# A change to a kernel

A Trainium2 kernel in raw Bass. Each change is traced through the code before it is run; then its result is given, and at the end why.

## The inputs

From the reference program:

~~~python
kernel_name = 'mk_conv_attn_hybrid_d2_conv_nchw128_a54a5c'
~~~

The reference program's inputs, by name, type and shape:

~~~text
x: float32 [8, 128, 64, 64]
L0_conv_pos_proj_w: float32 [128, 128]
L0_conv_local_w: float32 [128, 1, 3, 3]
L0_conv_W_in: float32 [4, 128, 648]
L0_conv_conv_w: float32 [4, 4, 384]
L0_conv_A_log: float32 [4, 8]
L0_conv_dt_bias: float32 [4, 8]
L0_conv_Dp: float32 [4, 8]
L0_conv_norm_w: float32 [4, 256]
L0_conv_W_out: float32 [4, 256, 128]
L0_conv_se_w1: float32 [5, 2]
L0_conv_se_b1: float32 [2]
L0_conv_se_w2: float32 [2, 5]
L0_conv_se_b2: float32 [5]
L0_conv_proj_w: float32 [128, 640]
L0_conv_gn_gamma: float32 [128]
L0_conv_gn_beta: float32 [128]
L1_attn_Wq: float32 [128, 128]
L1_attn_bq: float32 [128]
L1_attn_Wk: float32 [128, 128]
L1_attn_bk: float32 [128]
L1_attn_Wv: float32 [128, 128]
L1_attn_bv: float32 [128]
L1_ffn_router_w: float32 [128, 8]
L1_ffn_router_b: float32 [8]
L1_ffn_expert_w: float32 [8, 128, 128]
L1_ffn_expert_b: float32 [8, 128]
~~~

## The kernel

This version passes the check below. Parts that the changes do not touch are left out, as marked.

~~~python
from contextlib import ExitStack
import numpy as np
import concourse.bass as bass
from concourse import mybir
F32 = mybir.dt.float32
BF16 = mybir.dt.bfloat16
ALU = mybir.AluOpType
ACT = mybir.ActivationFunctionType
AX = mybir.AxisListType
P = 128
NB = 8
HW = 64
L = HW * HW
NBR = 4
DIN, DS, NH, HD = 256, 64, 8, 32
TAPS = 4
XT = 3
Q = 128
UT = 2 * Q
ROWS = UT // HW
NG = L // UT
BG = 2
BU = BG * NBR
ROWF = HW + 6
HEAD = 4
NE = 8
TT = 512
# ... lines 28 to 33 stand in the diff
LOG1P = [0.9999999991556807, -0.499999794913725, 0.33332497543045325, -0.24986496454167328, 0.19885820254416264,
         -0.16087622903223123, 0.12377995638908859, -0.0818804061299571, 0.041006571120306035,
         -0.013187825375511738, 0.0019866963583891365]
def hybrid_kernel(nc, a):
    with ExitStack() as ctx:
        def sb(name, shape, dt=F32):
            return ctx.enter_context(nc.sbuf_tensor(name, shape, dt))
        def sem(name):
            return ctx.enter_context(nc.semaphore(name))
        ident = sb("ident", [P, P])
        upto = sb("upto", [P, P])
        after = sb("after", [P, P])
# ... lines 46 to 49 left out
        sel = sb("sel", [96, 32], BF16)
        ident_b = sb("ident_b", [P, P], BF16)
        never = sb("never", [P, P], BF16)
        nsel = sb("nsel", [96, 32], BF16)
        small = sb("small", [P, 256])
        w_in = sb("w_in", [P, NBR, 648])
        conv_w = sb("conv_w", [P, NBR, XT, TAPS])
# ... lines 57 to 73 left out
        def par(name):
            return small[:, at[name][0]:at[name][1]]
# ... lines 76 to 80 left out
        pre = [sb(f"pre{i}", [P, XT, 3 + UT]) for i in range(2)]
# ... lines 82 to 84 left out
        xbc = [arena[:, i * XT * UT:(i + 1) * XT * UT].rearrange("c (t n) -> c t n", t=XT) for i in range(2, 4)]
        bt = [arena[:, 3072 + i * UT:3072 + (i + 1) * UT] for i in range(2)]
        xtok = [sb(f"xtok{i}", [P, XT, P]) for i in range(2)]
        ebuf = sb("ebuf", [P, NH, P])
        gm = [sb(f"gm{i}", [P, P]) for i in range(2)]
        mix = [sb(f"mix{i}", [P, NH, P]) for i in range(2)]
        xd = [sb(f"xd{i}", [P, 2, DIN]) for i in range(2)]
        dx = [sb(f"dx{i}", [P, DIN]) for i in range(2)]
        state = [sb(f"state{i}", [P, 2, DIN]) for i in range(NBR)]
        hd = [arena[:, 3584 + i * UT:3584 + (i + 1) * UT] for i in range(2)]
# ... lines 95 to 97 left out
        y4 = [sb(f"y4{i}", [P, 2, DIN]) for i in range(2)]
# ... lines 99 to 101 left out
        rs = sb("rs", [P, 2])
        mhalf = sb("mhalf", [P, 2])
        epsy = sb("epsy", [P, 2])
        tz = sb("tz", [P, 2, DIN])
        zg = [sb(f"zg{i}", [P, 2, DIN]) for i in range(2)]
        y5 = sb("y5", [P, 2, DIN])
# ... lines 108 to 112 left out
        ec = [sb(f"ec{i}", [P, 3, GC]) for i in range(2)]
        wd = [sb(f"wd{i}", [P, 2 * NBR, 2, NH]) for i in range(2)]
        cum = [sb(f"cum{i}", [96, UT], BF16) for i in range(2)]
# ... lines 116 to 134 left out
        C = slice(DS, P)
# ... lines 136 to 138 left out
        pz = bank("pz")
        pd = bank("pd", 2)
        py = bank("py")
        pt = bank("pt")
# ... lines 143 to 151 left out
        poly_step, part_step, past_kept, tap_step, y1_ready, y3_ready = (sem(n) for n in
# ... lines 153 to 155 left out
        se_ready, gn_step, group_mm, group_rsqrt, affine_ready, gelu_ready = (sem(n) for n in
            ("se_ready", "gn_step", "group_mm", "group_rsqrt", "affine_ready", "gelu_ready"))
        x1_ready, kv_step, logits_mm, logits_step, gate_step, gates_exp = (sem(n) for n in
            ("x1_ready", "kv_step", "logits_mm", "logits_step", "gate_step", "gates_exp"))
        gates_ready, gates_turned, gates_copied = (sem(n) for n in
# ... lines 161 to 168 stand in the diff
            ("mean_mm", "var_mm", "kv_mm", "q_mm", "expert_mm", "comb_mm"))
        dt_exp, cum_exp, pre_copied, conv_tanh_ready, bt_ready, xtok_ready = (sem(n) for n in
            ("dt_exp", "cum_exp", "pre_copied", "conv_tanh_ready", "bt_ready", "xtok_ready"))
        gm_ready, ebuf_ready, squared, tz_ready, yts_ready, branch_copied = (sem(n) for n in
# ... lines 173 to 184 stand in the diff
            for guard in guards:
                eng.sem_inc(guard, HEAD)
# ... lines 187 to 229 left out
        def _(pool):
# ... lines 231 to 237 left out
            def stage(b, g, i, p):
                pieces = scan_rows(i, ust[p][i][:].rearrange("c (r s) -> c r s", r=ROWS))
                for k, (rows, dst) in enumerate(pieces):
                    ins = pool.tensor_copy(dst, order(i, interior, g)[:, rows, :])
                ins.then_inc(staged, 1)
            with pool.Fori(0, NB) as b:
                pool.wait_ge(xp_ready, b + 1)
                pool.tensor_tensor(sv[:], epsy[:], epsy[:], ALU.mult).then_inc(image_begun, 1)
                for i in range(NBR):
# ... lines 247 to 251 left out
                    ins.then_inc(staged, 1)
                pool.wait_ge(cum_exp, HEAD + b * (NG + 1) + 1)
                pool.tensor_tensor(wd[0][:, :, 1, :], ec[0][:, 1, :].rearrange("c (u h) -> c u h", h=NH),
                                       wd[0][:, :, 0, :], ALU.mult).then_inc(wd_ready, 1)
# ... lines 256 to 261 stand in the diff
                    pool.wait_ge(y5_ready, HEAD + n - 1)
                    pool.tensor_tensor(y4[k % 2][:, j, :], y3[:], zg[k % 2][:, j, :], ALU.mult).then_inc(y4_ready, 1)
                def norm_factor(n):
                    pool.wait_ge(squared, HEAD + 2 * n + 2)
                    pool.wait_ge(y5_ready, HEAD + n)
                    pool.tensor_tensor(sv[:], ss[:], epsy[:], ALU.add).then_inc(sv_ready, 1)
                    pool.wait_ge(sv_ready, n + 1)
# ... lines 269 to 309 stand in the diff
                pool.tensor_tensor(gst[:, 8:9], gst[:, 7:8], mhalf[:, 0:1], ALU.pow).then_inc(group_rsqrt, 1)
# ... lines 311 to 317 stand in the diff
            mm(pyt[:, 0:HW], pos_w[DS:P, :], pos_t[DS:P, :], start=True, stop=True).then_inc(pos_mm, 1)
            pe.wait_ge(selectors_made, 1)
            def project_steps(p):
                for j in range(2):
                    for i in range(NBR):
                        o = XS + (j * NBR + i) * NH
# ... lines 324 to 326 left out
            def sum_decays(p):
                for q, w in enumerate((upto, after, ones)):
                    mm(px[:, XS + GC * (q + 1):XS + GC * (q + 2)], w[:], lna[:], start=True, stop=True,
                       skip_group_check=True)
                for j in range(2):
                    rows = lna3[:, j, :]
                    ins = mm(px[0:96, 2 * UT + j * Q:2 * UT + (j + 1) * Q], rows, upto[:], start=True, stop=True,
                             skip_group_check=True)
                ins.then_inc(cum_mm, 1)
            def project_x(i, p):
                for t in range(XT):
                    ins = mm(px[:, t * UT:(t + 1) * UT], w_in[:, i, DIN + t * P:DIN + (t + 1) * P], ust[p][i][:],
                             start=True, stop=True, skip_group_check=True)
                ins.then_inc(x_mm, 1)
            with pe.Fori(0, NB) as b:
                pe.wait_ge(xp_ready, b + 1)
                pe.wait_ge(staged, HEAD + (b * (NG + 1) + 1) * NBR)
                project_steps(0)
                pe.wait_ge(lna_ready, HEAD + b * (NG + 1) + 1)
                sum_decays(0)
# ... lines 347 to 383 stand in the diff
                        if j == 0:
                            pe.wait_ge(pre_copied, HEAD + x + k + 2)
                        mm(px[C, XS:XS + DIN], xtok[j][:, 2, 0:DS], xd[j][:, 1, :], start=True, stop=True,
# ... lines 387 to 395 stand in the diff
                        mm(py[:, DIN:2 * DIN], xbc[k % 2][C, 2, j * Q:(j + 1) * Q], state[k % NBR][C, j, :],
                               start=True, stop=True, skip_group_check=True).then_inc(y_mm, 1)
# ... lines 398 to 412 left out
                    def project_out(i, n, last):
                        pe.wait_ge(yts_ready, HEAD + n + 1)
                        pe.wait_ge(zg_ready, HEAD + (n + 1 if last else n + 2))
                        for t in range(2):
                            ins = mm(pz[:, 0:UT], w_out[:, i, t, :], yts[:, t, :], start=(t == 0), stop=(t == 1),
                                     skip_group_check=True)
                        ins.then_inc(out_mm, 1)
# ... lines 420 to 459 stand in the diff
                pe.wait_ge(sums_dve, b * 2 + 2)
                mm(pt[:, 0:5], ones[:], sums[:, 0:5], start=True, stop=True).then_inc(desc_mm, 1)
# ... lines 462 to 508 left out
                for s in range(L // P):
                    ins = mm(pz[:, s * NE:(s + 1) * NE], brf[1][:, s * P:(s + 1) * P], router[:], start=True, stop=True,
                             skip_group_check=True)
# ... lines 512 to 520 left out
                with pe.Fori(0, L // (2 * P)) as s2:
# ... lines 522 to 530 left out
                    for h in range(2):
# ... lines 532 to 536 left out
                        for x_ in range(NE):
                            ins = mm(o, mix[h][:, x_, :], ident[:], start=False, stop=(x_ == NE - 1))
                        ins.then_inc(comb_mm, 1)
        @block.scalar
        def _(act):
# ... lines 542 to 548 stand in the diff
            af(never[:], after[:], ACT.Copy, scale=NEVER)
            af(nsel[:], selbase[:], ACT.Copy, scale=-1.0).then_inc(selectors_made, 1)
            af(par("A"), par("A"), ACT.Exp).then_inc(a_step, 1)
            def step_sizes(q):
                act.wait_ge(dtx_ready, HEAD + q + 1)
                act.wait_ge(lna_ready, HEAD + q)
                af(dte[:, 0, :], dtx[:], ACT.Relu)
                af(dte[:, 1, :], dtx[:], ACT.Abs).then_inc(abs_ready, 1)
                act.wait_ge(abs_ready, q + 1)
                af(dte[:, 2, :], dte[:, 1, :], ACT.Exp, scale=-1.0).then_inc(dt_exp, 1)
            def decay_factors(q, p):
# ... lines 560 to 567 stand in the diff
                af(o[:, :, 3:3 + UT], px[:, 0:XS].rearrange("c (t n) -> c t n", t=XT), ACT.Copy).then_inc(pre_copied, 1)
                act.wait_ge(pre_copied, HEAD + xn + 1)
                af(past[i][:], o[:, :, UT:UT + 3], ACT.Copy).then_inc(past_kept, 1)
            def conv_tanh(k, xn):
                act.wait_ge(acc_ready, HEAD + xn + 1)
                act.wait_ge(xbc_ready, HEAD + xn)
                af(th[:], acc[k % 2], ACT.Tanh).then_inc(conv_tanh_ready, 1)
            def copy_b(k, xn):
                act.wait_ge(xbc_ready, HEAD + xn + 1)
                af(bt[k % 2][C, :], xbc[k % 2][0:DS, 2, :], ACT.Copy).then_inc(bt_ready, 1)
            with act.Fori(0, NB) as b:
# ... lines 579 to 605 stand in the diff
                        act.wait_ge(squared, HEAD + m)
                        af(sqj[:], y4[k % 2][:, j, :], ACT.Square, scale=DIN ** -0.5, accum_out=ss[:, j:j + 1]).then_inc(squared, 1)
                    def copy_turned(n):
                        act.wait_ge(yt_mm, HEAD + n + 1)
                        act.wait_ge(out_mm, HEAD + n)
                        af(yts[:].rearrange("c t n -> c (t n)"), pyt[:], ACT.Copy).then_inc(yts_ready, 1)
                    def store_branch(i, n, g):
                        act.wait_ge(out_mm, HEAD + n + 1)
                        pieces = scan_rows(i, pz[:, 0:UT].rearrange("c (r s) -> c r s", r=ROWS))
# ... lines 615 to 649 stand in the diff
                act.wait_ge(local_ready, b + 1)
                af(brf[4], brf[4], ACT.Gelu_apprx_tanh, accum_out=sums[:, 0:1]).then_inc(sums_act, 1)
                for i in range(2):
                    af(brf[i], brf[i], ACT.Copy, accum_out=sums[:, i + 1:i + 2]).then_inc(sums_act, 1)
# ... lines 654 to 707 left out
                with act.Fori(0, L // (2 * P)) as s2:
                    e = act.snap(b * (L // P) + s2 * 2)
                    for h in range(2):
                        act.wait_ge(expert_mm, HEAD + e + h - 1)
                        af(xst[h], brf[1][:, bass.ds(s2 * (2 * P) + h * P, P)], ACT.Copy).then_inc(xst_ready, 1)
        @block.vector
# ... lines 714 to 720 stand in the diff
            dve.wait_ge(weights_in, 16 * len(loads))
            dve.wait_ge(pos_mm, 1)
            v.tensor_scalar(conv_w[:], conv_w[:], 0.5, None, ALU.mult)
# ... lines 724 to 732 left out
            def step_bias(q):
                dve.wait_ge(dt_mm, HEAD + q + 1)
                dve.wait_ge(dt_exp, HEAD + q)
                v.tensor_tensor(dtx[:].rearrange("c (j n) -> c j n", j=2),
                                    px[:, XS:XS + GC].rearrange("c (j n) -> c j n", j=2),
                                    par("dtb").unsqueeze(1).broadcast_to([P, 2, NBR * NH]), ALU.add).then_inc(dtx_ready, 1)
# ... lines 739 to 761 left out
            def split_sums(q, p):
                src = px[0:96, 2 * UT:3 * UT]
                base = q * 5
# ... lines 765 to 767 left out
                v.tensor_tensor(cr[:], src, cum[p][:], ALU.subtract).then_inc(part_step, 1)
                dve.wait_ge(part_step, base + 2)
                v.tensor_copy(cum[p][32:64, :], cr[32:64, :]).then_inc(part_step, 1)
                v.tensor_copy(cum[p][64:96, :], cr[64:96, :]).then_inc(part_step, 1)
                dve.wait_ge(part_step, base + 4)
# ... lines 773 to 794 stand in the diff
                dve.wait_ge(bt_ready, HEAD + xn - 1)
                v.scalar_tensor_tensor(xbc[k % 2].rearrange("c t n -> c (t n)"),
                                           th[:].rearrange("c t n -> c (t n)"), 1.0,
                                           acc[k % 2].rearrange("c t n -> c (t n)"), ALU.add, ALU.mult).then_inc(xbc_ready, 1)
            with dve.Fori(0, NB) as b:
# ... lines 800 to 803 left out
                v.tensor_tensor(interior[:, 0:HW, 0:HW], br[0][:], pos[:, 0, :].unsqueeze(2).broadcast_to([P, HW, HW]),
                                    ALU.add).then_inc(row_added, 1)
                dve.wait_ge(row_added, b + 1)
                v.tensor_tensor(interior[:, 0:HW, 0:HW], interior[:, 0:HW, 0:HW],
                                    pos[:, 1, :].unsqueeze(1).broadcast_to([P, HW, HW]), ALU.add).then_inc(xp_ready, 1)
# ... lines 809 to 822 stand in the diff
                        v.tensor_tensor(
                            xd[j][:].rearrange("c q (h d) -> c q h d", h=NH),
# ... lines 825 to 833 stand in the diff
                    def update_state(i, j, m):
                        dve.wait_ge(state_mm, HEAD + m + 1)
                        dve.wait_ge(hd_ready, HEAD + m + 1)
                        v.tensor_tensor(state[i][C, 1 - j, :], hd[j][C, :], px[C, XS:XS + DIN], ALU.add).then_inc(state_ready, 1)
                    def add_outputs(k, j, m):
                        p, i = k // NBR, k % NBR
                        ji = j * NBR + i
                        dve.wait_ge(y_mm, HEAD + m + 1)
                        dve.wait_ge(y2_ready, HEAD + m)
                        v.tensor_tensor(y1[:].rearrange("c (h d) -> c h d", h=NH),
                                            py[:, DIN:2 * DIN].rearrange("c (h d) -> c h d", h=NH),
                                            ec[p][:, 0, ji * NH:(ji + 1) * NH].unsqueeze(2).broadcast_to([P, NH, HD]),
                                            ALU.mult).then_inc(y1_ready, 1)
                        dve.wait_ge(y1_ready, m + 1)
                        dve.wait_ge(y3_ready, m)
                        v.tensor_tensor(y2[:], y1[:], py[:, 0:DIN], ALU.add).then_inc(y2_ready, 1)
# ... lines 850 to 890 stand in the diff
                    dve.wait_ge(local_step, b * 8 + r)
                    dy, dx_ = r // 3, r % 3
                    ins = v.scalar_tensor_tensor(br[4], xp[:, dy:dy + HW, dx_:dx_ + HW], local_w[:, r:r + 1], br[4],
                                                 ALU.mult, ALU.add)
# ... lines 895 to 1052 left out
def kernel(**inputs):
# ... lines 1054 to 1056 left out
    pre = "L0_conv_"
    w = {k: np.ascontiguousarray(v) for k, v in inputs.items()}
    half = P // 2
# ... lines 1060 to 1098 left out
~~~

## The check

Each version is built for the chip and then run in the instruction-level simulator with its race detector on. The run must end, and the outputs must be finite and agree with the reference within bounds. A version can fail by a data race, a semaphore race, a deadlock, NaN or inf, wrong values, a read of memory that it has not written, or a refusal by the build. The simulator fills memory that was never written with NaN and refuses most reads of bytes that still belong to an earlier tile.

## Change 1, to the kernel above

~~~diff
--- before.py
+++ after.py
@@ -28,6 +28,8 @@
 NT = L // TT
 NEVER = -1e30
 LN_EPS, GN_EPS = 1e-5, 1e-5
+CONVS = NG * NBR + 1
+AHEAD = 2 * NG * NBR + 1
 GC = 2 * NBR * NH
 SE_STEPS, GN_STEPS, GATE_STEPS = 7, 5, 19
 TROW = TT // HW
@@ -161,8 +163,8 @@
             ("gates_ready", "gates_turned", "gates_copied"))
         staged, wd_ready, dx_ready, hd_ready, y4_ready, rs_ready = (sem(n) for n in
             ("staged", "wd_ready", "dx_ready", "hd_ready", "y4_ready", "rs_ready"))
-        dt_mm, cum_mm, x_mm, turn_mm, pairs_mm, decay_mm = (sem(n) for n in
-            ("dt_mm", "cum_mm", "x_mm", "turn_mm", "pairs_mm", "decay_mm"))
+        dt_mm, cum_mm, x_mm, pairs_mm, decay_mm = (sem(n) for n in
+            ("dt_mm", "cum_mm", "x_mm", "pairs_mm", "decay_mm"))
         y_mm, state_mm, z_mm, yt_mm, out_mm, proj_mm = (sem(n) for n in
             ("y_mm", "state_mm", "z_mm", "yt_mm", "out_mm", "proj_mm"))
         mean_mm, var_mm, kv_mm, q_mm, expert_mm, comb_mm = (sem(n) for n in
@@ -173,12 +175,12 @@
             ("gm_ready", "ebuf_ready", "squared", "tz_ready", "yts_ready", "branch_copied"))
         proj_copied, squares_ready, rstd_ready, k_ready, q_ready, xst_ready = (sem(n) for n in
             ("proj_copied", "squares_ready", "rstd_ready", "k_ready", "q_ready", "xst_ready"))
-        ln_ready, = (sem(n) for n in
-            ("ln_ready",))
+        ln_ready, y5_ready = (sem(n) for n in
+            ("ln_ready", "y5_ready"))
         dtx_ready, lna_ready, cum_ready, acc_ready, xbc_ready, mix_ready = (sem(n) for n in
             ("dtx_ready", "lna_ready", "cum_ready", "acc_ready", "xbc_ready", "mix_ready"))
-        xd_ready, state_ready, y2_ready, zg_ready, y5_ready, fused_ready = (sem(n) for n in
-            ("xd_ready", "state_ready", "y2_ready", "zg_ready", "y5_ready", "fused_ready"))
+        xd_ready, state_ready, y2_ready, zg_ready, fused_ready = (sem(n) for n in
+            ("xd_ready", "state_ready", "y2_ready", "zg_ready", "fused_ready"))
         centered, normed, kv_summed, x2_ready, weighed, out_ready = (sem(n) for n in
             ("centered", "normed", "kv_summed", "x2_ready", "weighed", "out_ready"))
         def head_start(eng, guards):
@@ -256,6 +258,7 @@
                 def y34(n, m, j, k):
                     pool.wait_ge(y2_ready, HEAD + m + 1)
                     pool.wait_ge(y4_ready, HEAD + m)
+                    pool.wait_ge(dx_ready, HEAD + m + 1)
                     pool.tensor_tensor(y3[:], y2[:], dx[j][:], ALU.add).then_inc(y3_ready, 1)
                     pool.wait_ge(y3_ready, m + 1)
                     pool.wait_ge(zg_ready, HEAD + n + 1)
@@ -269,41 +272,48 @@
                     pool.tensor_tensor(rs[:], sv[:], mhalf[:], ALU.pow).then_inc(rs_ready, 1)
                 with pool.Fori(0, NG // BG) as gg:
                     u, c = pool.snap(b * (NG * NBR) + gg * BU), pool.snap(b * (NG * NBR * 2) + gg * 2 * BU)
+                    a_ = pool.snap(b * AHEAD + gg * 2 * BU)
                     g17, g2 = pool.snap(b * (NG + 1) + gg * BG), pool.snap(gg * BG)
+                    def skip_term(j, m, t):
+                        pool.wait_ge(xtok_ready, HEAD + t + 1)
+                        pool.wait_ge(y4_ready, HEAD + m - 1)
+                        pool.tensor_tensor(
+                            dx[j][:].rearrange("c (h d) -> c h d", h=NH),
+                            xtok[j][:, 0:2, :].rearrange("c a (h d) -> c (a h) d", d=HD),
+                            par("Dp")[:, i * NH:(i + 1) * NH].unsqueeze(2).broadcast_to([P, NH, HD]),
+                            ALU.mult).then_inc(dx_ready, 1)
+                    def decay_state(j, m):
+                        pool.wait_ge(cum_exp, HEAD + g17 + p + 1)
+                        pool.wait_ge(state_ready, HEAD + (m - 1 if j == 0 else m))
+                        dec = ec[p][:, 2, (j * NBR + i) * NH:(j * NBR + i + 1) * NH]
+                        pool.tensor_tensor(
+                            hd[j].rearrange("c (h d) -> c h d", h=NH),
+                            state[i][:, j, :].rearrange("c (h d) -> c h d", h=NH),
+                            dec.unsqueeze(2).broadcast_to([P, NH, HD]), ALU.mult).then_inc(hd_ready, 1)
                     for k in range(BU):
                         i, p = k % NBR, k // NBR
                         n, m = u + k, c + 2 * k
-                        for j in range(2):
-                            pool.wait_ge(xtok_ready, HEAD + m + j + 1)
-                            pool.wait_ge(y4_ready, HEAD + m + j - 1)
+                        if i == 3:
+                            pool.wait_ge(cum_exp, HEAD + g17 + p + 2)
+                            pool.wait_ge(xd_ready, HEAD + m - 6)
+                            w = 1 - p
                             pool.tensor_tensor(
-                                dx[j][:].rearrange("c (h d) -> c h d", h=NH),
-                                xtok[j][:, 0:2, :].rearrange("c a (h d) -> c (a h) d", d=HD),
-                                par("Dp")[:, i * NH:(i + 1) * NH].unsqueeze(2).broadcast_to([P, NH, HD]), ALU.mult).then_inc(dx_ready, 1)
-                            if j == 0 and k > 0:
-                                y34(n - 1, m - 1, 1, k - 1)
-                                norm_factor(n - 1)
-                            pool.wait_ge(cum_exp, HEAD + g17 + p + 1)
-                            pool.wait_ge(state_ready, HEAD + (m - 1 if j == 0 else m + 1))
-                            if j == 0 and i < 2:
-                                pool.wait_ge(z_mm, HEAD + b * (NG * NBR) + (g2 + p + 1) * NBR + 2 * i + 1 - 7)
-                            dec = ec[p][:, 2, (j * NBR + i) * NH:(j * NBR + i + 1) * NH]
-                            pool.tensor_tensor(
-                                hd[j].rearrange("c (h d) -> c h d", h=NH),
-                                state[i][:, j, :].rearrange("c (h d) -> c h d", h=NH),
-                                dec.unsqueeze(2).broadcast_to([P, NH, HD]), ALU.mult).then_inc(hd_ready, 1)
-                            if j == 0 and i < 2:
-                                for q in (2 * i, 2 * i + 1):
-                                    stage(b, g2 + p + 1, q, 1 - p)
-                            if j == 0 and i == 3:
-                                pool.wait_ge(cum_exp, HEAD + g17 + p + 2)
-                                pool.wait_ge(xd_ready, HEAD + m - 2)
-                                w = 1 - p
-                                pool.tensor_tensor(
-                                    wd[w][:, :, 1, :], ec[w][:, 1, :].rearrange("c (u h) -> c u h", h=NH),
-                                    wd[w][:, :, 0, :], ALU.mult).then_inc(wd_ready, 1)
-                            if j == 1:
-                                y34(n, m, 0, k)
+                                wd[w][:, :, 1, :], ec[w][:, 1, :].rearrange("c (u h) -> c u h", h=NH),
+                                wd[w][:, :, 0, :], ALU.mult).then_inc(wd_ready, 1)
+                        decay_state(0, m)
+                        if k > 0:
+                            y34(n - 1, m - 1, 1, k - 1)
+                        skip_term(0, m, a_ + 2 * k)
+                        if k > 0:
+                            norm_factor(n - 1)
+                        if i == 0:
+                            pool.wait_ge(z_mm, HEAD + n)
+                        skip_term(1, m + 1, a_ + 2 * k + 1)
+                        if i == 0:
+                            for q in range(NBR):
+                                stage(b, g2 + p + 1, q, 1 - p)
+                        decay_state(1, m + 1)
+                        y34(n, m, 0, k)
                     y34(u + BU - 1, c + 2 * BU - 1, 1, BU - 1)
                     norm_factor(u + BU - 1)
                 pool.wait_ge(gn_step, b * GN_STEPS + 4)
@@ -311,7 +321,7 @@
         @block.tensor
         def _(pe):
             mm = nc.tensor.matmul
-            head_start(pe, (dt_mm, cum_mm, x_mm, turn_mm, pairs_mm, decay_mm, y_mm, state_mm, z_mm, yt_mm, out_mm,
+            head_start(pe, (dt_mm, cum_mm, x_mm, pairs_mm, decay_mm, y_mm, state_mm, z_mm, yt_mm, out_mm,
                             proj_mm, mean_mm, var_mm, kv_mm, q_mm, expert_mm, comb_mm))
             pe.wait_ge(weights_in, 16 * len(loads))
             mm(pt[:, 0:HW], pos_w[0:DS, :], pos_t[0:DS, :], start=True, stop=True)
@@ -347,37 +357,40 @@
                 pe.wait_ge(cum_exp, HEAD + b * (NG + 1) + 1)
                 pe.wait_ge(cum_ready, HEAD + b * (NG + 1) + 1)
                 project_x(0, 0)
+                def decays(k, j, g, q):
+                    p, i = k // NBR % 2, k % NBR
+                    pe.wait_ge(cum_ready, HEAD + g + k // NBR + 1)
+                    pe.wait_ge(ebuf_ready, HEAD + q)
+                    part = cum[p][:, j * Q:(j + 1) * Q]
+                    for half in range(2):
+                        r = i * NH + half * 4
+                        mm(pd[:, half * 512:(half + 1) * 512], ident_b[:], never[:].unsqueeze(1).broadcast_to([P, 4, P]),
+                           start=True, stop=False, skip_group_check=True)
+                        mm(pd[:, half * 512:(half + 1) * 512], part, nsel[:, r:r + 4].unsqueeze(2).broadcast_to([96, 4, P]),
+                           start=False, stop=False, skip_group_check=True)
+                        for h in range(4):
+                            ins = mm(pd[:, half * 512 + h * Q:half * 512 + (h + 1) * Q],
+                                     sel[:, r + h:r + h + 1].broadcast_to([96, P]), part,
+                                     start=False, stop=(h == 3), skip_group_check=True)
+                    ins.then_inc(decay_mm, 1)
+                def turn_and_pair(k, j, v_, q):
+                    pe.wait_ge(xbc_ready, HEAD + v_ + k + 1)
+                    pe.wait_ge(xtok_ready, HEAD + q)
+                    pe.wait_ge(gm_ready, HEAD + q)
+                    for t in range(XT):
+                        nc.tensor.transpose(pt[:, t * P:(t + 1) * P], xbc[k % 2][:, t, j * Q:(j + 1) * Q], ident[:])
+                    pe.wait_ge(bt_ready, HEAD + v_ + k + 1)
+                    mm(pt[:, XT * P:XT * P + P], bt[k % 2][C, j * Q:(j + 1) * Q],
+                       xbc[k % 2][C, 2, j * Q:(j + 1) * Q], start=True, stop=True,
+                       skip_group_check=True).then_inc(pairs_mm, 1)
+                decays(0, 0, b * (NG + 1), b * AHEAD)
+                pe.wait_ge(pre_copied, HEAD + b * CONVS + 1)
+                project_x(1, 0)
+                turn_and_pair(0, 0, b * CONVS, b * AHEAD)
                 with pe.Fori(0, NG // BG) as gg:
                     u, c = pe.snap(b * (NG * NBR) + gg * BU), pe.snap(b * (NG * NBR * 2) + gg * 2 * BU)
-                    x, g17 = pe.snap(b * (NG * NBR + 1) + gg * BU), pe.snap(b * (NG + 1) + gg * BG)
-                    us = pe.snap(b * ((NG + 1) * NBR) + gg * BU)
-                    def turn(k, j, m):
-                        pe.wait_ge(xbc_ready, HEAD + x + k + 1)
-                        pe.wait_ge(gm_ready, HEAD + m)
-                        pe.wait_ge(xtok_ready, HEAD + m)
-                        for t in range(XT):
-                            ins = nc.tensor.transpose(pt[:, t * P:(t + 1) * P], xbc[k % 2][:, t, j * Q:(j + 1) * Q], ident[:])
-                        ins.then_inc(turn_mm, 1)
-                    def decays(k, j, m):
-                        p, i = k // NBR, k % NBR
-                        pe.wait_ge(cum_ready, HEAD + g17 + p + 1)
-                        pe.wait_ge(ebuf_ready, HEAD + m)
-                        part = cum[p][:, j * Q:(j + 1) * Q]
-                        for half in range(2):
-                            r = i * NH + half * 4
-                            mm(pd[:, half * 512:(half + 1) * 512], ident_b[:], never[:].unsqueeze(1).broadcast_to([P, 4, P]),
-                               start=True, stop=False, skip_group_check=True)
-                            mm(pd[:, half * 512:(half + 1) * 512], part, nsel[:, r:r + 4].unsqueeze(2).broadcast_to([96, 4, P]),
-                               start=False, stop=False, skip_group_check=True)
-                            for h in range(4):
-                                ins = mm(pd[:, half * 512 + h * Q:half * 512 + (h + 1) * Q], sel[:, r + h:r + h + 1].broadcast_to([96, P]), part,
-                                         start=False, stop=(h == 3), skip_group_check=True)
-                        ins.then_inc(decay_mm, 1)
-                    def pairs(k, j, m):
-                        pe.wait_ge(bt_ready, HEAD + x + k + 1)
-                        pe.wait_ge(xtok_ready, HEAD + m + 1)
-                        mm(pt[:, XT * P:XT * P + P], bt[k % 2][C, j * Q:(j + 1) * Q],
-                               xbc[k % 2][C, 2, j * Q:(j + 1) * Q], start=True, stop=True, skip_group_check=True).then_inc(pairs_mm, 1)
+                    x, g17 = pe.snap(b * CONVS + gg * BU), pe.snap(b * (NG + 1) + gg * BG)
+                    us, a_ = pe.snap(b * ((NG + 1) * NBR) + gg * BU), pe.snap(b * AHEAD + gg * 2 * BU)
                     def add_state(k, j, m):
                         pe.wait_ge(xd_ready, HEAD + m + 1)
                         pe.wait_ge(state_ready, HEAD + m)
@@ -387,9 +400,9 @@
                                skip_group_check=True).then_inc(state_mm, 1)
                     def outputs(k, j, m):
                         pe.wait_ge(mix_ready, HEAD + m + 1)
+                        pe.wait_ge(xd_ready, HEAD + m + 1)
                         pe.wait_ge(y2_ready, HEAD + m)
-                        if j == 1:
-                            pe.wait_ge(state_ready, HEAD + m)
+                        pe.wait_ge(state_ready, HEAD + m)
                         for h in range(NH):
                             mm(py[:, h * HD:(h + 1) * HD], mix[j][:, h, :], xd[j][:, 0, h * HD:(h + 1) * HD],
                                start=True, stop=True, skip_group_check=True)
@@ -420,40 +433,38 @@
                     for k in range(BU):
                         n, m = u + k, c + 2 * k
                         p, i = k // NBR, k % NBR
-                        if i == 2:
+                        decays(k, 1, g17, a_ + 2 * k + 1)
+                        turn_and_pair(k, 1, x, a_ + 2 * k + 1)
+                        if i == 1:
                             pe.wait_ge(staged, HEAD + us + NBR * (p + 2))
-                            pe.wait_ge(pre_copied, HEAD + x + k + 1)
+                            pe.wait_ge(pre_copied, HEAD + x + k + 2)
                             pe.wait_ge(state_ready, HEAD + m)
                             project_steps(1 - p)
-                        if i == 3:
+                        if i == 2:
                             pe.wait_ge(lna_ready, HEAD + g17 + p + 2)
-                            pe.wait_ge(pre_copied, HEAD + x + k + 1)
+                            pe.wait_ge(pre_copied, HEAD + x + k + 2)
                             pe.wait_ge(state_ready, HEAD + m)
                             sum_decays(1 - p)
-                        turn(k, 0, m)
-                        decays(k, 0, m)
-                        pairs(k, 0, m)
-                        pe.wait_ge(staged, HEAD + us + k + 2)
-                        pe.wait_ge(pre_copied, HEAD + x + k + 1)
-                        pe.wait_ge(state_ready, HEAD + m)
+                        outputs(k, 0, m)
+                        if i == 1:
+                            pe.wait_ge(dtx_ready, HEAD + g17 + p + 2)
                         if i == 2:
-                            pe.wait_ge(dtx_ready, HEAD + g17 + p + 2)
-                        if i == 3:
                             pe.wait_ge(cum_exp, HEAD + g17 + p + 2)
                             pe.wait_ge(cum_ready, HEAD + g17 + p + 2)
-                        project_x((k + 1) % NBR, ((k + 1) // NBR) % 2)
-                        turn(k, 1, m + 1)
                         add_state(k, 0, m)
-                        decays(k, 1, m + 1)
-                        pairs(k, 1, m + 1)
-                        outputs(k, 0, m)
                         gate(k, n)
                         if k > 0:
                             turn_back(n - 1)
+                        decays(k + 1, 0, g17, a_ + 2 * k + 2)
                         add_state(k, 1, m + 1)
                         outputs(k, 1, m + 1)
                         if k > 0:
                             project_out((k - 1) % NBR, n - 1, False)
+                        turn_and_pair(k + 1, 0, x, a_ + 2 * k + 2)
+                        pe.wait_ge(staged, HEAD + us + k + 3)
+                        pe.wait_ge(pre_copied, HEAD + x + k + 2)
+                        pe.wait_ge(state_ready, HEAD + m + 2)
+                        project_x((k + 2) % NBR, ((k + 2) // NBR) % 2)
                     turn_back(u + BU - 1)
                     project_out(NBR - 1, u + BU - 1, True)
                 pe.wait_ge(sums_act, b * 3 + 3)
@@ -542,7 +553,7 @@
             af = nc.scalar.activation
             head_start(act, (dt_exp, cum_exp, pre_copied, conv_tanh_ready, bt_ready, xtok_ready, gm_ready, ebuf_ready,
                              squared, tz_ready, yts_ready, branch_copied, proj_copied, squares_ready, rstd_ready, k_ready,
-                             q_ready, xst_ready, ln_ready))
+                             q_ready, xst_ready, ln_ready, y5_ready))
             act.wait_ge(weights_in, 16 * len(loads))
             af(sel[:], selbase[:], ACT.Copy)
             af(ident_b[:], ident[:], ACT.Copy)
@@ -560,8 +571,8 @@
                 act.wait_ge(cum_mm, HEAD + q + 1)
                 act.wait_ge(cum_ready, HEAD + q + 1)
                 af(ec[p][:].rearrange("c a n -> c (a n)"), px[:, XS + GC:XS + 4 * GC], ACT.Exp).then_inc(cum_exp, 1)
-            def copy_pre(k, i, xn):
-                act.wait_ge(x_mm, HEAD + xn + 1)
+            def copy_pre(k, i, b, xn):
+                act.wait_ge(x_mm, HEAD + xn + b + 1)
                 act.wait_ge(acc_ready, HEAD + xn - 1)
                 o = pre[k % 2]
                 af(o[:, :, 0:3], past[i][:], ACT.Copy)
@@ -579,27 +590,28 @@
                 step_sizes(b * (NG + 1))
                 act.wait_ge(hd_ready, HEAD + b * (NG * NBR * 2))
                 decay_factors(b * (NG + 1), 0)
-                copy_pre(0, 0, b * (NG * NBR + 1))
-                conv_tanh(0, b * (NG * NBR + 1))
-                copy_b(0, b * (NG * NBR + 1))
+                copy_pre(0, 0, b, b * CONVS)
+                conv_tanh(0, b * CONVS)
+                copy_b(0, b * CONVS)
+                def copy_tokens(j, m, q):
+                    act.wait_ge(pairs_mm, HEAD + q + 1)
+                    act.wait_ge(xd_ready, HEAD + m - 1)
+                    act.wait_ge(dx_ready, HEAD + m - 1)
+                    act.wait_ge(state_mm, HEAD + m - 1)
+                    af(xtok[j][:], pt[:, 0:XT * P].rearrange("c (t n) -> c t n", t=XT), ACT.Copy).then_inc(xtok_ready, 1)
+                    act.wait_ge(mix_ready, HEAD + m - 1)
+                    af(gm[j][:], pt[:, XT * P:(XT + 1) * P], ACT.Copy).then_inc(gm_ready, 1)
+                def decay_exp(m, q):
+                    act.wait_ge(decay_mm, HEAD + q + 1)
+                    act.wait_ge(mix_ready, HEAD + m)
+                    af(ebuf[:].rearrange("c h t -> c (h t)"), pd[:], ACT.Exp).then_inc(ebuf_ready, 1)
+                decay_exp(b * (NG * NBR * 2), b * AHEAD)
+                copy_tokens(0, b * (NG * NBR * 2), b * AHEAD)
                 with act.Fori(0, NG // BG) as gg:
                     u, c = act.snap(b * (NG * NBR) + gg * BU), act.snap(b * (NG * NBR * 2) + gg * 2 * BU)
-                    x, g17 = act.snap(b * (NG * NBR + 1) + gg * BU), act.snap(b * (NG + 1) + gg * BG)
+                    x, a_ = act.snap(b * CONVS + gg * BU), act.snap(b * AHEAD + gg * 2 * BU)
+                    g17 = act.snap(b * (NG + 1) + gg * BG)
                     g2 = act.snap(gg * BG)
-                    def copy_tokens(j, m):
-                        act.wait_ge(turn_mm, HEAD + m + 1)
-                        act.wait_ge(xd_ready, HEAD + m - 1)
-                        act.wait_ge(dx_ready, HEAD + m - 1)
-                        act.wait_ge(state_mm, HEAD + m - 1)
-                        af(xtok[j][:], pt[:, 0:XT * P].rearrange("c (t n) -> c t n", t=XT), ACT.Copy).then_inc(xtok_ready, 1)
-                    def decay_exp(j, m):
-                        act.wait_ge(decay_mm, HEAD + m + 1)
-                        act.wait_ge(mix_ready, HEAD + m)
-                        af(ebuf[:].rearrange("c h t -> c (h t)"), pd[:], ACT.Exp).then_inc(ebuf_ready, 1)
-                    def copy_pairs(j, m):
-                        act.wait_ge(pairs_mm, HEAD + m + 1)
-                        act.wait_ge(mix_ready, HEAD + m - 1)
-                        af(gm[j][:], pt[:, XT * P:(XT + 1) * P], ACT.Copy).then_inc(gm_ready, 1)
                     def square(k, j, m):
                         act.wait_ge(y4_ready, HEAD + m + 1)
                         act.wait_ge(rs_ready, HEAD + u + k)
@@ -615,35 +627,42 @@
                         for rows, src in pieces:
                             ins = af(order(i, br[i][:], g)[:, rows, :], src, ACT.Copy)
                         ins.then_inc(branch_copied, 1)
+                    def norm_outputs(k, n):
+                        act.wait_ge(rs_ready, HEAD + n + 1)
+                        act.wait_ge(yt_mm, HEAD + n)
+                        for j in range(2):
+                            ins = af(y5[:, j, :], y4[k % 2][:, j, :], ACT.Copy, scale=rs[:, j:j + 1])
+                        ins.then_inc(y5_ready, 1)
                     for k in range(BU):
                         n, m = u + k, c + 2 * k
                         p, i = k // NBR, k % NBR
+                        copy_pre(k + 1, (k + 1) % NBR, b, x + k + 1)
+                        copy_tokens(1, m + 1, a_ + 2 * k + 1)
                         if i == 2:
-                            step_sizes(g17 + p + 1)
-                        copy_tokens(0, m)
-                        if i == 3:
                             act.wait_ge(y2_ready, HEAD + m - 4)
                             act.wait_ge(hd_ready, HEAD + m - 4)
                             decay_factors(g17 + p + 1, 1 - p)
-                        copy_pairs(0, m)
-                        decay_exp(0, m)
+                        decay_exp(m + 1, a_ + 2 * k + 1)
                         if k > 0:
                             square(k - 1, 1, m - 1)
-                        copy_pre(k + 1, (k + 1) % NBR, x + k + 1)
-                        copy_tokens(1, m + 1)
-                        copy_pairs(1, m + 1)
-                        decay_exp(1, m + 1)
+                        if i == 1:
+                            step_sizes(g17 + p + 1)
+                        if k > 0:
+                            norm_outputs(k - 1, n - 1)
                         act.wait_ge(z_mm, HEAD + n + 1)
                         act.wait_ge(zg_ready, HEAD + n)
                         af(tz[:].rearrange("c j d -> c (j d)"), pz[:], ACT.Tanh, scale=0.5).then_inc(tz_ready, 1)
-                        conv_tanh(k + 1, x + k + 1)
                         if k > 0:
                             copy_turned(n - 1)
+                        conv_tanh(k + 1, x + k + 1)
+                        decay_exp(m + 2, a_ + 2 * k + 2)
                         square(k, 0, m)
                         copy_b(k + 1, x + k + 1)
                         if k > 0:
                             store_branch((k - 1) % NBR, n - 1, g2 + (k - 1) // NBR)
+                        copy_tokens(0, m + 2, a_ + 2 * k + 2)
                     square(BU - 1, 1, c + 2 * BU - 1)
+                    norm_outputs(BU - 1, u + BU - 1)
                     copy_turned(u + BU - 1)
                     store_branch(NBR - 1, u + BU - 1, g2 + BG - 1)
                 act.wait_ge(branch_copied, HEAD + (b + 1) * (NG * NBR))
@@ -714,7 +733,7 @@
         def _(dve):
             v = nc.vector
             head_start(dve, (image_done, dtx_ready, lna_ready, cum_ready, acc_ready, xbc_ready, mix_ready, xd_ready, state_ready,
-                             y2_ready, zg_ready, y5_ready, fused_ready, centered, normed, kv_summed, x2_ready, weighed,
+                             y2_ready, zg_ready, fused_ready, centered, normed, kv_summed, x2_ready, weighed,
                              out_ready))
             v.memset(xp[:], 0.0)
             v.memset(eps[:], LN_EPS)
@@ -773,22 +792,23 @@
                 v.tensor_tensor(cr2[64:96, :], cr[64:96, :], cum[p][64:96, :], ALU.subtract).then_inc(part_step, 1)
                 dve.wait_ge(part_step, base + 5)
                 v.tensor_copy(cum[p][64:96, :], cr2[64:96, :]).then_inc(cum_ready, 1)
-            def convolve(k, i, xn):
-                dve.wait_ge(pre_copied, HEAD + xn + 1)
-                dve.wait_ge(xbc_ready, HEAD + xn - 1)
+            def convolve(k, i, xn, taps):
                 base = xn * (XT * (TAPS - 1))
                 o = acc[k % 2]
-                for t in range(XT):
-                    v.tensor_scalar(o[:, t, :], pre[k % 2][:, t, 0:UT], conv_w[:, i, t, 0:1], None, ALU.mult).then_inc(tap_step, 1)
-                for r in range(1, TAPS):
+                for r in taps:
                     for t in range(XT):
-                        dve.wait_ge(tap_step, base + (r - 1) * XT + t + 1)
-                        last = r == TAPS - 1
-                        ins = v.scalar_tensor_tensor(o[:, t, :], pre[k % 2][:, t, r:r + UT], conv_w[:, i, t, r:r + 1],
-                                                     o[:, t, :], ALU.mult, ALU.add)
-                        if not last:
+                        if r == 0:
+                            dve.wait_ge(pre_copied, HEAD + xn + 1)
+                            dve.wait_ge(xbc_ready, HEAD + xn - 1)
+                            ins = v.tensor_scalar(o[:, t, :], pre[k % 2][:, t, 0:UT], conv_w[:, i, t, 0:1], None, ALU.mult)
+                        else:
+                            dve.wait_ge(tap_step, base + (r - 1) * XT + t + 1)
+                            ins = v.scalar_tensor_tensor(o[:, t, :], pre[k % 2][:, t, r:r + UT], conv_w[:, i, t, r:r + 1],
+                                                         o[:, t, :], ALU.mult, ALU.add)
+                        if r < TAPS - 1:
                             ins.then_inc(tap_step, 1)
-                ins.then_inc(acc_ready, 1)
+                if TAPS - 1 in taps:
+                    ins.then_inc(acc_ready, 1)
             def silu(k, xn, m):
                 dve.wait_ge(conv_tanh_ready, HEAD + xn + 1)
                 dve.wait_ge(y_mm, HEAD + m)
@@ -809,14 +829,15 @@
                 step_bias(b * (NG + 1))
                 softplus(b * (NG + 1), 0)
                 split_sums(b * (NG + 1), 0)
-                convolve(0, 0, b * (NG * NBR + 1))
-                silu(0, b * (NG * NBR + 1), b * (NG * NBR * 2))
+                convolve(0, 0, b * CONVS, range(TAPS))
+                silu(0, b * CONVS, b * (NG * NBR * 2))
                 with dve.Fori(0, NG // BG) as gg:
                     u, c = dve.snap(b * (NG * NBR) + gg * BU), dve.snap(b * (NG * NBR * 2) + gg * 2 * BU)
-                    x, g17 = dve.snap(b * (NG * NBR + 1) + gg * BU), dve.snap(b * (NG + 1) + gg * BG)
-                    def scale_tokens(k, j, m):
+                    x, a_ = dve.snap(b * CONVS + gg * BU), dve.snap(b * AHEAD + gg * 2 * BU)
+                    g17 = dve.snap(b * (NG + 1) + gg * BG)
+                    def scale_tokens(k, j, m, q):
                         p, i = k // NBR, k % NBR
-                        dve.wait_ge(xtok_ready, HEAD + m + 1)
+                        dve.wait_ge(xtok_ready, HEAD + q + 1)
                         dve.wait_ge(wd_ready, HEAD + g17 + p + 1)
                         dve.wait_ge(y_mm, HEAD + m - 1)
                         ji = j * NBR + i
@@ -825,9 +846,9 @@
                             xtok[j][:, 0:2, :].rearrange("c a (h d) -> c (a h) d", d=HD)
                             .unsqueeze(1).broadcast_to([P, 2, NH, HD]),
                             wd[p][:, ji, :, :].unsqueeze(3).broadcast_to([P, 2, NH, HD]), ALU.mult).then_inc(xd_ready, 1)
-                    def mix_pairs(j, m):
-                        dve.wait_ge(ebuf_ready, HEAD + m + 1)
-                        dve.wait_ge(gm_ready, HEAD + m + 1)
+                    def mix_pairs(j, m, q):
+                        dve.wait_ge(ebuf_ready, HEAD + q + 1)
+                        dve.wait_ge(gm_ready, HEAD + q + 1)
                         dve.wait_ge(y_mm, HEAD + m - 1)
                         v.tensor_tensor(mix[j][:], ebuf[:], gm[j][:].unsqueeze(1)
                                             .broadcast_to([P, NH, P]), ALU.mult).then_inc(mix_ready, 1)
@@ -850,41 +871,30 @@
                     for k in range(BU):
                         n, m = u + k, c + 2 * k
                         p, i = k // NBR, k % NBR
+                        mix_pairs(0, m, a_ + 2 * k)
+                        scale_tokens(k, 0, m, a_ + 2 * k)
+                        if i == 1:
+                            step_bias(g17 + p + 1)
                         if i == 2:
-                            step_bias(g17 + p + 1)
-                        scale_tokens(k, 0, m)
-                        if i == 3:
                             split_sums(g17 + p + 1, 1 - p)
-                        mix_pairs(0, m)
-                        convolve(k + 1, (k + 1) % NBR, x + k + 1)
-                        if k > 0:
-                            k1 = k - 1
-                            dve.wait_ge(rs_ready, HEAD + n)
-                            dve.wait_ge(yt_mm, HEAD + n - 1)
-                            for j in range(2):
-                                ins = v.tensor_scalar(y5[:, j, :], y4[k1 % 2][:, j, :], rs[:, j:j + 1], None, ALU.mult)
-                            ins.then_inc(y5_ready, 1)
-                        update_state(i, 0, m)
-                        scale_tokens(k, 1, m + 1)
-                        mix_pairs(1, m + 1)
-                        add_outputs(k, 0, m)
+                        convolve(k + 1, (k + 1) % NBR, x + k + 1, (0, 1))
+                        scale_tokens(k, 1, m + 1, a_ + 2 * k + 1)
+                        mix_pairs(1, m + 1, a_ + 2 * k + 1)
+                        convolve(k + 1, (k + 1) % NBR, x + k + 1, (2, 3))
                         dve.wait_ge(tz_ready, HEAD + n + 1)
                         dve.wait_ge(y4_ready, HEAD + m - 2)
                         v.scalar_tensor_tensor(zg[k % 2][:].rearrange("c j d -> c (j d)"),
-                                                   tz[:].rearrange("c j d -> c (j d)"), 1.0, pz[:], ALU.add, ALU.mult).then_inc(zg_ready, 1)
+                                               tz[:].rearrange("c j d -> c (j d)"), 1.0, pz[:],
+                                               ALU.add, ALU.mult).then_inc(zg_ready, 1)
+                        add_outputs(k, 0, m)
+                        update_state(i, 0, m)
                         silu(k + 1, x + k + 1, m)
                         update_state(i, 1, m + 1)
                         add_outputs(k, 1, m + 1)
-                        if i == 2:
+                        if i == 1:
                             softplus(g17 + p + 1, 1 - p)
-                    k1 = BU - 1
-                    dve.wait_ge(rs_ready, HEAD + u + BU)
-                    dve.wait_ge(yt_mm, HEAD + u + BU - 1)
-                    for j in range(2):
-                        ins = v.tensor_scalar(y5[:, j, :], y4[k1 % 2][:, j, :], rs[:, j:j + 1], None, ALU.mult)
-                    ins.then_inc(y5_ready, 1)
                 dve.wait_ge(branch_copied, HEAD + (b + 1) * (NG * NBR))
-                dve.wait_ge(bt_ready, HEAD + (b + 1) * (NG * NBR + 1))
+                dve.wait_ge(bt_ready, HEAD + (b + 1) * CONVS)
                 dve.wait_ge(xp_ready, b + 1)
                 v.tensor_scalar(br[4], xp[:, 0:HW, 0:HW], local_w[:, 0:1], None, ALU.mult).then_inc(local_step, 1)
                 for r in range(1, 9):
~~~

### Trace

1. The diff, hunk by hunk.
- Constants: `CONVS = 65`, `AHEAD = 129`.
- Semaphores: `turn_mm` goes; `y5_ready` moves from Vector's head start to Scalar's.
- Pool: `dx_ready` wait in `y34`; `skip_term`, `decay_state` and staging reordered; `wd` before `decay_state(0, m)`.
- TensorE: `decays` and `turn_and_pair` one half-step ahead, `project_x` two branches ahead, `project_steps` at i=1, `sum_decays` at i=2, `outputs(k,0)` before `add_state(k,0)`. Banks of pt, pd, px, py.
- Scalar: one `copy_tokens` fills `xtok` and `gm`; `decay_exp` ahead; `norm_outputs` writes `y5`.
- Vector: convolution split by taps, new order, `y5` removed.

2. Counts of the ahead stream. TensorE does one `decays` in the prologue, then `decays(k, 1)` and `decays(k + 1, 0)` for 64 branches: 1+128 = 129 = `AHEAD`. Pairs, `xtok_ready`, `gm_ready` and `ebuf_ready` also give 129. In image 1 the first waits are on `HEAD + 129`, the exact total of image 0. At gg=0, k=0 the odd item is q=1; at k=3 it is 7, the next even item 8; the last even item at gg=7, k=7 is 112+16 = 128. Real steps stay at 128 per image through `m`. The counts agree.

3. `x_mm`: the prologue gives 2 and the loop 64, so 66 per image against 65 copies. `act.wait_ge(x_mm, HEAD + xn + b + 1)` gives 65b+b = 66b. Correct. Staging gives 68 per image; `project_x` waits for `us + k + 3`. At k=0 that is 3 of 4; at k=3 it is 6, group 1 staged at i=0; at gg=7, k=7 it is 66 of 68. The slot `((k + 2) // NBR) % 2` gives `ust[0][1]` there, where group 16 was staged.

4. Does staging all four slots at i=0 overwrite `ust[1-p]` still being read? Its last reader in the previous group is the gate of n-1, and `pool.wait_ge(z_mm, HEAD + n)` covers it; earlier `project_x` and `project_steps` precede it on TensorE, whose matmuls complete in program order. Closed.

5. px: `project_x` covers columns 0 to 767, `sum_decays` 512 to 767 and 832 to 1023, `project_steps` and `add_state` start at 768, all but the first 512 in the second bank. At i=1, `project_steps` waits for `pre_copied` x+k+2 and `state_ready` m. Vector's `step_bias` reads it; TensorE waits for `dtx_ready` before `add_state`. At i=2 `cum_exp` and `cum_ready` play that part. `add_state(k,1)` waits for `state_ready` m+1. The final `project_x` waits for `state_ready` m+2, so Scalar's next `copy_pre`, gated by `x_mm`, cannot meet Vector's read of the bank. No collision.

6. pt: `turn_and_pair` waits on both `xtok_ready` and `gm_ready` at q, so both Scalar reads of item q-1 are over. The copy waits for `pairs_mm`, which comes after the three transposes on one in-order engine, so dropping `turn_mm` loses nothing. pd: `decays` waits for `ebuf_ready` q. `ebuf` itself is protected by `mix_ready` m.

7. Does `outputs(k,0)` before `add_state(k,0)` break `xd[0]`? `scale_tokens` for m waits for `y_mm` m-1, meaning outputs of m-2, and that wait no longer implies that `add_state` of m-2 has read `xd[0][:, 1, :]`. Vector already executed `update_state` of m-2, which waits for `state_mm` m-1. That wait supplies the order. For j=1 `add_state` still precedes `outputs`.

8. State: `outputs(k,0)` reads half 0, written by the previous group's `update_state(i,1)`; `state_ready` m covers it. This group's write of half 0 waits for `state_mm` m+2, issued after `outputs(k,0)`. Pool's `decay_state(1, m+1)` waits for m+1, after half 1 is written. `hd[0]` is rewritten after `state_ready` m-1 and `hd[1]` after m: both cover their last readers.

9. `dx` and `xtok`: `skip_term(0,m)` waits for `y4_ready` m-1, so `y34` of m-2 has read `dx[0]`. `y34` of m waits for `dx_ready` m+1. `copy_tokens` of m waits for xd, dx and state_mm at m-1, the three readers of m-2. The last extra item of an image has no reader, and is ordered before the tail by Scalar's later `branch_copied`.

10. `y5` on Scalar: `rs_ready` n+1 orders `rs` and, through `squared`, both halves of `y4`; `yt_mm` n orders the old transpose read. Pool rewrites `rs` after `y5_ready` n and `y4[k % 2]` after n-1. Scalar's head start gives `y5_ready` its 4 and Vector's no longer does. A per-partition scale operand is a form ACTIVATE takes, as the Trainium skill's ScalarE page states; whether the builder restricts it for Copy is not printed.

11. `ec` and `wd`: at i=2, `y2_ready` and `hd_ready` m-4 mean the previous group's m-5 is done. At i=3, `xd_ready` m-6 is the group's start, so all old `wd[w]` readers are done. `softplus` now ends i=1; `sum_decays` at i=2 waits for its `lna_ready`, `decay_factors` follows, then Pool's `wd`. Softplus internals are left out.

12. Deadlock, k=1 (i=1): Scalar copies pre 2 and turned item 3; TensorE can then run `project_steps`, since staging ended in k=0; Vector's `step_bias` passes. Pool gives `y34` of m-1, Scalar squares it, then `step_sizes`, then `norm_outputs` after Pool's `norm_factor`, which needs no later Vector work. TensorE's `outputs(k,0)`, `add_state(k,0)` and gate need mix, xd and dtx. Tanh of z then frees zg, then `add_outputs(k,0)`, whose `y3_ready` m Pool has given. `update_state(0)` frees Pool's `decay_state(1)`, then `y34` of m, Scalar's square, and Vector's second `add_outputs`.

13. k=2: `split_sums` needs `cum_mm`; `sum_decays` needs `pre_copied`, already given, and lna from k=1; Scalar's `decay_factors` comes before `decay_exp(m+1)`, and `split_sums` comes before `mix_pairs(1)`. No cycle. k=7: `decays(8,0)` waits for `cum_ready` g17+3 = 17b+17, the image's total. `turn_and_pair(8,0)` needs silu 8 and `copy_b` 8, both before the waiting Scalar copy. TensorE then turns back the last branch, after `norm_outputs(BU - 1)`. It ends.

14. Split convolution: nine `tap_step` increments per branch; taps 2 wait for base+4 to base+6, taps 3 for base+7 to base+9, `acc_ready` only with tap 3. `pre` is reused after `acc_ready` xn-1. Consistent.

15. Forecast: the riskiest new access is the rewrite of `xd[0]` after the output/state swap, closed by the `state_mm` wait in `update_state`. The gate and turn-back waits, softplus internals and tail aliases are left out and leave some doubt. No printed line shows a fault, so a pass is expected.

Verdict before the run: it passes the check (chance of passing: 80 in 100).

### Result

The version passed the check.

## Why change 1 passed

A near version failed with a data race:

~~~text
RaceCondition: Single-core race (core 0)
READ(dx0) without proper synchronization with prior op WRITE(dx0) which is Pool instruction #19, but this READ is only synchronized with Pool instructions through #18.
Prior Instruction I-236 :  PL TensorTensor wait:S[y4_ready]>=R[Pool_tmp_224] out=[dt.float32@dx0_set:[[256, 128], [1, 256]]] in=[dt.float32@xtok0_set:[[384, 128], [1, 256]], dt.float32@small_set+64:[[256, 128], [1, 8], [0, 32]]] op=AluOpType.mult  update:S[dx_ready]++1
[cut]
~~~

From that version to this one:

~~~diff
--- before.py
+++ after.py
@@ -259,4 +259,5 @@
                     pool.wait_ge(y2_ready, HEAD + m + 1)
                     pool.wait_ge(y4_ready, HEAD + m)
+                    pool.wait_ge(dx_ready, HEAD + m + 1)
                     pool.tensor_tensor(y3[:], y2[:], dx[j][:], ALU.add).then_inc(y3_ready, 1)
                     pool.wait_ge(y3_ready, m + 1)
~~~

The weakest place is Pool's `y34(n, m, 0, k)` reading `dx[0]`. The change puts `decay_state(0, m)` before `skip_term(0, m, a_ + 2 * k)`. An `hd_ready` count of m+1 therefore no longer shows that the `dx[0]` write has finished. Vector also runs `add_outputs(k, 0, m)` before `update_state(i, 0, m)`, so `y2_ready` does not carry even that count.

For k > 0, `norm_factor(n - 1)` stands between write and read, and its wait on `sv_ready` covers the earlier Pool write. At k = 0 the wait between them that reaches furthest into Pool's own recent work is the one on `state_ready` in `decay_state(1, m + 1)`. It shows that `update_state(i, 0, m)` is done, and with it `decay_state(0, m)`, the Pool instruction just before the `dx[0]` write, but not the write itself. For j = 1, `update_state(i, 1, m + 1)` waits on the later `decay_state(1, m + 1)` and precedes the matching `add_outputs`.

In this version `pool.wait_ge(dx_ready, HEAD + m + 1)` orders the read directly. The near version lacks only that line. Its message names the `dx0` write, Pool instruction #19, with the read synchronized only through #18. The added wait stands directly before the `y3` add, and the version with it passed, so the read is that add in `y34`; that it is the trip k = 0 follows from the order of the code.

In the old kernel `decay_state`'s work followed the `dx` write, and Vector's `update_state(i, 0, m)` preceded `add_outputs(k, 0, m)`, so `y2_ready` carried the order.

The deciding rule comes from the message: Pool program order alone does not order this pair. Both operands start at partition 0, so each core reads its own partitions; harm on a chip is unlikely by the skill page, and not run.

The trace in hindsight. The forecast was right. Step 9 decided it, with "`y34` of m waits for `dx_ready` m+1", though it did not say which former chain through `hd_ready` the reordering had removed. Recounted: 129 ahead items, 66 `x_mm` increments against 65 copies, 66 of 68 staged, `cum_ready` 17b+17, and nine `tap_step` increments.

Step 15 ranked `xd[0]` as riskiest; the near version's run shows that the `dx[0]` read was an exposed one.

Step 10's doubt about a per-partition scale with Copy is settled for the build and the simulator. Steps 11 and 15 left softplus internals, gate and turn-back waits and the tail open; the pass settles these for the checker only.

To carry over. When a Pool write is moved behind another Pool instruction whose semaphore used to cover it, check that the later Pool read has its own wait, and test the first loop trip, where conditional work that supplies a wait is absent.
